# Order of the second layer norm's split, the third norm's rows, the first MLP products and the routed-row transpose in the steady batch loop

A Trainium2 kernel in raw Bass, reviewed for correctness before it was run.

## The reference

~~~python
import numpy as np
import jax
import jax.numpy as jnp
def _softmax(x, axis=-1):
    return jax.nn.softmax(x, axis=axis)
def _gelu(x):
    return jax.nn.gelu(x, approximate=True)
def _silu(x):
    return jax.nn.silu(x)
def _sigmoid(x):
    return jax.nn.sigmoid(x)
def _layernorm(x, axis=-1, eps=1e-05):
    m = jnp.mean(x, axis=axis, keepdims=True)
    v = jnp.var(x, axis=axis, keepdims=True)
    return (x - m) / jnp.sqrt(v + eps)
def _scatter_add(tgt, idx, src, axis=0):
    return tgt.at[idx].add(src)
def _segment_sum(src, seg, n):
    return jax.ops.segment_sum(src, seg, n)
kernel_name = 'mk_seq_postln_d1_jaxref_r4_b829c3'
def setup_inputs(seed: int=0):
    np.random.seed(seed)
    _w = jnp.asarray
    def _L0_attn_setup():
        import jax, jax.numpy as jnp
        import numpy as np
        B, N, D = (2, 1024, 256)
        DS = 256
        H = 1024
        EPS = 1e-05
        def _layernorm(x, w, b):
            mu = jnp.mean(x, axis=-1, keepdims=True)
            var = jnp.mean((x - mu) ** 2, axis=-1, keepdims=True)
            return (x - mu) * jax.lax.rsqrt(var + EPS) * w + b
        def _selective_scan(deltaA, deltaB_u):
            def step(h, inp):
                dA, dBu = inp
                h = dA * h + dBu
                return (h, h)
            h0 = jnp.zeros((deltaB_u.shape[0], deltaB_u.shape[2]), deltaB_u.dtype)
            _, ys = jax.lax.scan(step, h0, (jnp.swapaxes(deltaA, 0, 1), jnp.swapaxes(deltaB_u, 0, 1)))
            return jnp.swapaxes(ys, 0, 1)
        def _forward(x, norm1_w, norm1_b, gate_w, gate_b, state_w, state_b, out_w, out_b, norm2_w, norm2_b, mlp_w1, mlp_b1, mlp_w2, mlp_b2):
            xn = _layernorm(x, norm1_w, norm1_b)
            g = xn @ gate_w + gate_b
            gate, gate_gate = jnp.split(g, 2, axis=-1)
            gate = jax.nn.silu(gate)
            gate_gate = jax.nn.silu(gate_gate)
            u = xn * gate @ state_w + state_b
            Bm = gate_gate @ state_w + state_b
            delta = jax.nn.softplus(jnp.mean(xn @ state_w + state_b, axis=-1, keepdims=True))
            deltaA = jnp.exp(-delta)
            deltaB_u = delta * Bm * u
            y = _selective_scan(deltaA, deltaB_u)
            ssm_out = y @ out_w + out_b
            x = x + ssm_out
            x2 = _layernorm(x, norm2_w, norm2_b)
            mlp = jax.nn.gelu(x2 @ mlp_w1 + mlp_b1, approximate=False) @ mlp_w2 + mlp_b2
            return x + mlp
        key = jax.random.key(seed)
        ks = jax.random.split(key, 12)
        s = 0.02
        p = lambda k, shape: jax.random.normal(k, shape, jnp.float32) * s
        return {'x': jax.random.normal(ks[0], (B, N, D), jnp.float32), 'norm1_w': jnp.ones((D,), jnp.float32), 'norm1_b': jnp.zeros((D,), jnp.float32), 'gate_w': p(ks[1], (D, 2 * D)), 'gate_b': p(ks[2], (2 * D,)), 'state_w': p(ks[3], (D, DS)), 'state_b': p(ks[4], (DS,)), 'out_w': p(ks[5], (DS, D)), 'out_b': p(ks[6], (D,)), 'norm2_w': jnp.ones((D,), jnp.float32), 'norm2_b': jnp.zeros((D,), jnp.float32), 'mlp_w1': p(ks[7], (D, H)), 'mlp_b1': p(ks[8], (H,)), 'mlp_w2': p(ks[9], (H, D)), 'mlp_b2': p(ks[10], (D,))}
    _L0_attn_in = _L0_attn_setup()
    def _L0_ffn_setup():
        import jax, jax.numpy as jnp
        import numpy as np
        from jax.scipy.linalg import expm
        B, S, D, E, K, NROT = (2, 512, 256, 8, 2, 3)
        EPS = 1e-05
        def _gelu(x):
            return jax.nn.gelu(x, approximate=False)
        def _forward(x, ln_gamma, ln_beta, abel_w, abel_b, moe_gate_w, moe_gate_b, ew1, eb1, ew2, eb2, gens, gc_w, gc_b):
            residual = x
            mu = jnp.mean(x, axis=-1, keepdims=True)
            var = jnp.mean((x - mu) ** 2, axis=-1, keepdims=True)
            xn = (x - mu) * jax.lax.rsqrt(var + EPS) * ln_gamma + ln_beta
            abel_out = _gelu(xn @ abel_w + abel_b)
            logits = xn @ moe_gate_w + moe_gate_b
            topw, topi = jax.lax.top_k(logits, K)
            topw = jax.nn.softmax(topw, axis=-1)
            w_dense = jnp.sum(jax.nn.one_hot(topi, E, dtype=xn.dtype) * topw[..., None], axis=-2)
            h = _gelu(jnp.einsum('bsd,edh->ebsh', xn, ew1) + eb1[:, None, None, :])
            eo = jnp.einsum('ebsh,ehd->ebsd', h, ew2) + eb2[:, None, None, :]
            moe_out = jnp.einsum('ebsd,bse->bsd', eo, w_dense)
            for i in range(NROT):
                moe_out = moe_out @ expm(gens[i])
            combined = jnp.concatenate([abel_out, moe_out], axis=-1)
            gate = jax.nn.sigmoid(combined @ gc_w + gc_b)
            mixed = abel_out * (1.0 - gate) + moe_out * gate
            return residual + mixed
        key = jax.random.key(seed)
        ks = jax.random.split(key, 16)
        sc = 0.02
        x = jax.random.normal(ks[0], (B, S, D), jnp.float32)
        ln_gamma = 1.0 + sc * jax.random.normal(ks[1], (D,), jnp.float32)
        ln_beta = sc * jax.random.normal(ks[2], (D,), jnp.float32)
        abel_w = sc * jax.random.normal(ks[3], (D, D), jnp.float32)
        abel_b = sc * jax.random.normal(ks[4], (D,), jnp.float32)
        moe_gate_w = sc * jax.random.normal(ks[5], (D, E), jnp.float32)
        moe_gate_b = sc * jax.random.normal(ks[6], (E,), jnp.float32)
        ew1 = sc * jax.random.normal(ks[7], (E, D, 2 * D), jnp.float32)
        eb1 = sc * jax.random.normal(ks[8], (E, 2 * D), jnp.float32)
        ew2 = sc * jax.random.normal(ks[9], (E, 2 * D, D), jnp.float32)
        eb2 = sc * jax.random.normal(ks[10], (E, D), jnp.float32)
        g = sc * jax.random.normal(ks[11], (NROT, D, D), jnp.float32)
        gens = 0.5 * (g - jnp.swapaxes(g, -1, -2))
        gc_w = sc * jax.random.normal(ks[12], (2 * D, 1), jnp.float32)
        gc_b = sc * jax.random.normal(ks[13], (1,), jnp.float32)
        return dict(x=x, ln_gamma=ln_gamma, ln_beta=ln_beta, abel_w=abel_w, abel_b=abel_b, moe_gate_w=moe_gate_w, moe_gate_b=moe_gate_b, ew1=ew1, eb1=eb1, ew2=ew2, eb2=eb2, gens=gens, gc_w=gc_w, gc_b=gc_b)
    _L0_ffn_in = _L0_ffn_setup()
    _d = {'L0_attn_x': _L0_attn_in['x'], 'L0_attn_norm1_w': _L0_attn_in['norm1_w'], 'L0_attn_norm1_b': _L0_attn_in['norm1_b'], 'L0_attn_gate_w': _L0_attn_in['gate_w'], 'L0_attn_gate_b': _L0_attn_in['gate_b'], 'L0_attn_state_w': _L0_attn_in['state_w'], 'L0_attn_state_b': _L0_attn_in['state_b'], 'L0_attn_out_w': _L0_attn_in['out_w'], 'L0_attn_out_b': _L0_attn_in['out_b'], 'L0_attn_norm2_w': _L0_attn_in['norm2_w'], 'L0_attn_norm2_b': _L0_attn_in['norm2_b'], 'L0_attn_mlp_w1': _L0_attn_in['mlp_w1'], 'L0_attn_mlp_b1': _L0_attn_in['mlp_b1'], 'L0_attn_mlp_w2': _L0_attn_in['mlp_w2'], 'L0_attn_mlp_b2': _L0_attn_in['mlp_b2'], 'L0_ffn_ln_gamma': _L0_ffn_in['ln_gamma'], 'L0_ffn_ln_beta': _L0_ffn_in['ln_beta'], 'L0_ffn_abel_w': _L0_ffn_in['abel_w'], 'L0_ffn_abel_b': _L0_ffn_in['abel_b'], 'L0_ffn_moe_gate_w': _L0_ffn_in['moe_gate_w'], 'L0_ffn_moe_gate_b': _L0_ffn_in['moe_gate_b'], 'L0_ffn_ew1': _L0_ffn_in['ew1'], 'L0_ffn_eb1': _L0_ffn_in['eb1'], 'L0_ffn_ew2': _L0_ffn_in['ew2'], 'L0_ffn_eb2': _L0_ffn_in['eb2'], 'L0_ffn_gens': _L0_ffn_in['gens'], 'L0_ffn_gc_w': _L0_ffn_in['gc_w'], 'L0_ffn_gc_b': _L0_ffn_in['gc_b']}
    _x0 = _d['L0_attn_x']
    _d['L0_attn_x'] = jax.random.normal(jax.random.fold_in(jax.random.key(seed), 1), (8, 512, 256), dtype=_x0.dtype)
    del _x0
    return _d
def reference(L0_attn_x, L0_attn_norm1_w, L0_attn_norm1_b, L0_attn_gate_w, L0_attn_gate_b, L0_attn_state_w, L0_attn_state_b, L0_attn_out_w, L0_attn_out_b, L0_attn_norm2_w, L0_attn_norm2_b, L0_attn_mlp_w1, L0_attn_mlp_b1, L0_attn_mlp_w2, L0_attn_mlp_b2, L0_ffn_ln_gamma, L0_ffn_ln_beta, L0_ffn_abel_w, L0_ffn_abel_b, L0_ffn_moe_gate_w, L0_ffn_moe_gate_b, L0_ffn_ew1, L0_ffn_eb1, L0_ffn_ew2, L0_ffn_eb2, L0_ffn_gens, L0_ffn_gc_w, L0_ffn_gc_b):
    def _L0_attn_ref(x, norm1_w, norm1_b, gate_w, gate_b, state_w, state_b, out_w, out_b, norm2_w, norm2_b, mlp_w1, mlp_b1, mlp_w2, mlp_b2):
        import jax, jax.numpy as jnp
        import numpy as np
        B, N, D = (2, 1024, 256)
        DS = 256
        H = 1024
        EPS = 1e-05
        def _layernorm(x, w, b):
            mu = jnp.mean(x, axis=-1, keepdims=True)
            var = jnp.mean((x - mu) ** 2, axis=-1, keepdims=True)
            return (x - mu) * jax.lax.rsqrt(var + EPS) * w + b
        def _selective_scan(deltaA, deltaB_u):
            def step(h, inp):
                dA, dBu = inp
                h = dA * h + dBu
                return (h, h)
            h0 = jnp.zeros((deltaB_u.shape[0], deltaB_u.shape[2]), deltaB_u.dtype)
            _, ys = jax.lax.scan(step, h0, (jnp.swapaxes(deltaA, 0, 1), jnp.swapaxes(deltaB_u, 0, 1)))
            return jnp.swapaxes(ys, 0, 1)
        def _forward(x, norm1_w, norm1_b, gate_w, gate_b, state_w, state_b, out_w, out_b, norm2_w, norm2_b, mlp_w1, mlp_b1, mlp_w2, mlp_b2):
            xn = _layernorm(x, norm1_w, norm1_b)
            g = xn @ gate_w + gate_b
            gate, gate_gate = jnp.split(g, 2, axis=-1)
            gate = jax.nn.silu(gate)
            gate_gate = jax.nn.silu(gate_gate)
            u = xn * gate @ state_w + state_b
            Bm = gate_gate @ state_w + state_b
            delta = jax.nn.softplus(jnp.mean(xn @ state_w + state_b, axis=-1, keepdims=True))
            deltaA = jnp.exp(-delta)
            deltaB_u = delta * Bm * u
            y = _selective_scan(deltaA, deltaB_u)
            ssm_out = y @ out_w + out_b
            x = x + ssm_out
            x2 = _layernorm(x, norm2_w, norm2_b)
            mlp = jax.nn.gelu(x2 @ mlp_w1 + mlp_b1, approximate=False) @ mlp_w2 + mlp_b2
            return x + mlp
        return _forward(x, norm1_w, norm1_b, gate_w, gate_b, state_w, state_b, out_w, out_b, norm2_w, norm2_b, mlp_w1, mlp_b1, mlp_w2, mlp_b2)
    def _L0_ffn_ref(x, ln_gamma, ln_beta, abel_w, abel_b, moe_gate_w, moe_gate_b, ew1, eb1, ew2, eb2, gens, gc_w, gc_b):
        import jax, jax.numpy as jnp
        import numpy as np
        from jax.scipy.linalg import expm
        B, S, D, E, K, NROT = (2, 512, 256, 8, 2, 3)
        EPS = 1e-05
        def _gelu(x):
            return jax.nn.gelu(x, approximate=False)
        def _forward(x, ln_gamma, ln_beta, abel_w, abel_b, moe_gate_w, moe_gate_b, ew1, eb1, ew2, eb2, gens, gc_w, gc_b):
            residual = x
            mu = jnp.mean(x, axis=-1, keepdims=True)
            var = jnp.mean((x - mu) ** 2, axis=-1, keepdims=True)
            xn = (x - mu) * jax.lax.rsqrt(var + EPS) * ln_gamma + ln_beta
            abel_out = _gelu(xn @ abel_w + abel_b)
            logits = xn @ moe_gate_w + moe_gate_b
            topw, topi = jax.lax.top_k(logits, K)
            topw = jax.nn.softmax(topw, axis=-1)
            w_dense = jnp.sum(jax.nn.one_hot(topi, E, dtype=xn.dtype) * topw[..., None], axis=-2)
            h = _gelu(jnp.einsum('bsd,edh->ebsh', xn, ew1) + eb1[:, None, None, :])
            eo = jnp.einsum('ebsh,ehd->ebsd', h, ew2) + eb2[:, None, None, :]
            moe_out = jnp.einsum('ebsd,bse->bsd', eo, w_dense)
            for i in range(NROT):
                moe_out = moe_out @ expm(gens[i])
            combined = jnp.concatenate([abel_out, moe_out], axis=-1)
            gate = jax.nn.sigmoid(combined @ gc_w + gc_b)
            mixed = abel_out * (1.0 - gate) + moe_out * gate
            return residual + mixed
        return _forward(x, ln_gamma, ln_beta, abel_w, abel_b, moe_gate_w, moe_gate_b, ew1, eb1, ew2, eb2, gens, gc_w, gc_b)
    x = L0_attn_x
    x = _layernorm(x + _L0_attn_ref(x, L0_attn_norm1_w, L0_attn_norm1_b, L0_attn_gate_w, L0_attn_gate_b, L0_attn_state_w, L0_attn_state_b, L0_attn_out_w, L0_attn_out_b, L0_attn_norm2_w, L0_attn_norm2_b, L0_attn_mlp_w1, L0_attn_mlp_b1, L0_attn_mlp_w2, L0_attn_mlp_b2), axis=-1)
    x = _layernorm(x + _L0_ffn_ref(x, L0_ffn_ln_gamma, L0_ffn_ln_beta, L0_ffn_abel_w, L0_ffn_abel_b, L0_ffn_moe_gate_w, L0_ffn_moe_gate_b, L0_ffn_ew1, L0_ffn_eb1, L0_ffn_ew2, L0_ffn_eb2, L0_ffn_gens, L0_ffn_gc_w, L0_ffn_gc_b), axis=-1)
    return x
_drawn_inputs = setup_inputs
def setup_inputs(seed=0):
    import zlib
    import numpy as np
    out = dict(_drawn_inputs(seed))
    spreads = {'L0_attn_norm1_w': (1.0, 0.6),
     'L0_attn_norm1_b': (0.0, 0.8),
     'L0_attn_norm2_w': (1.0, 0.6),
     'L0_attn_norm2_b': (0.0, 2.0)}
    factors = {'L0_attn_gate_w': 8.0,
     'L0_attn_gate_b': 8.0,
     'L0_attn_state_w': 8.0,
     'L0_attn_state_b': 8.0,
     'L0_attn_out_w': 8.0,
     'L0_attn_out_b': 42.88,
     'L0_attn_mlp_b1': 64.0,
     'L0_attn_mlp_b2': 43.248,
     'L0_ffn_ln_gamma': 8.0,
     'L0_ffn_ln_beta': 8.0,
     'L0_ffn_abel_b': 8.0,
     'L0_ffn_moe_gate_w': 4.405,
     'L0_ffn_moe_gate_b': 8.0,
     'L0_ffn_ew1': 4.137,
     'L0_ffn_eb1': 8.0,
     'L0_ffn_ew2': 4.022,
     'L0_ffn_eb2': 33.488,
     'L0_ffn_gens': 8.0,
     'L0_ffn_gc_w': 8.0,
     'L0_attn_mlp_w1': 4.143,
     'L0_attn_mlp_w2': 4.326}
    for name, (base, spread) in spreads.items():
        noise = np.random.default_rng([zlib.crc32(name.encode()), seed]).standard_normal(out[name].shape)
        drawn = base * np.exp(spread * noise) if base else spread * noise
        out[name] = jnp.asarray(drawn.astype(out[name].dtype))
    for name, factor in factors.items():
        out[name] = (out[name] * factor).astype(out[name].dtype)
    return out
~~~

## The kernel before

This version passed the check below.

Parts that the change does not touch are left out, as marked.

~~~python
import concourse.bass as bass
from concourse import mybir
from contextlib import ExitStack
F32 = mybir.dt.float32
BF16 = mybir.dt.bfloat16
I32 = mybir.dt.int32
U32 = mybir.dt.uint32
ALU = mybir.AluOpType
ACT = mybir.ActivationFunctionType
AX = mybir.AxisListType
P = 128
BATCHES, TOKENS, D = 8, 512, 256
KC = D // P
TT = TOKENS // P
HID = 1024
HC = HID // P
EPS = 1e-5
NE, FE = 8, 512
FC = FE // P
NTILES = BATCHES * TT
SLOT = 256
ST = SLOT // P
QT = 2 * NTILES * P // SLOT + NE - 1
REGION = NTILES * P
HOME, FIRST, SECOND_W, MORE_W = D, D + 1, D + 2, D + 3
DG = D + 1
ROW = D + 8
TW = D + NE
NOWHERE = 1 << 20
# ... lines 30 to 43 left out
GENS = 3
SQ_MAX = 20
# ... lines 46 to 52 left out
def phase_a(nc, t, kept, scratch, added):
# ... lines 54 to 59 left out
    with ctx:
        def sb(name, shape, dt=F32):
            return ctx.enter_context(nc.sbuf_tensor(name, shape, dt))
        def pb(name, shape, dt=F32):
            return ctx.enter_context(nc.psum_tensor(name, shape, dt))
        used = []
        def sem(name):
            used.append(ctx.enter_context(nc.semaphore(name)))
# ... lines 68 to 82 left out
        state_b = sb("state_b", [P, KC])
        mlp_b1 = sb("mlp_b1", [P, HC])
        gc1_row = sb("gc1_row", [P, D])
        x1 = sb("x1", [P, TT, D])
# ... lines 87 to 92 left out
        mlp_w1 = sb("mlp_w1", [P, 2, KC, HID], BF16)
        mlp_w2 = sb("mlp_w2", [P, 2, HC, D], BF16)
        z1 = tokens_of(over_weights(TT * D))
        xn = chunks_of(over_weights(KC * TOKENS))
# ... lines 97 to 106 left out
        weights = [(gate_w, "gate_w", KC, 2 * D), (state_w, "state_w", KC, D), (out_w, "out_w", KC, D),
                   (mlp_w1, "mlp_w1", KC, HID), (mlp_w2, "mlp_w2", HC, D)]
        staged = sb("staged", [P, 2, TT * DG + TT * D])
        mean_full = z2[:, 0].rearrange("p (k n) -> p k n", k=KC)
# ... lines 111 to 132 left out
        HR = 4
        MAT = GENS * KC * D
        shared = sb("shared", [P, 6 * MAT])
        h_s = shared[:, 0:4096].bitcast(BF16).rearrange("p (s k n) -> p s k n", s=2, k=HC)
        hf = shared[:, 4096:6144].rearrange("p (k n) -> p k n", k=HR)
        v = shared[:, 6144:7168].rearrange("p (t d) -> p t d", t=TT)
# ... lines 139 to 146 left out
        COEFS = (C2 / C1, C1 / C3, C7 * C3 / C5, CY2, C3 * C5)
# ... lines 148 to 151 left out
        RAW = len(raw)
# ... lines 153 to 224 left out
        LAST = BATCHES - 1
        LAG = 2
# ... lines 227 to 411 left out
        def _(act):
# ... lines 413 to 498 left out
            def gelus(j, ks):
                for k in ks:
                    act.wait_ge(m_done, HC * j + k + 1)
                    wait(act, h_tail, HC * j + k + 1 - HR)
                    nc.scalar.activation(hf[:, k % HR], bank[5 + (2 + k) % 3][:, :], ACT.Gelu,
                                         bias=mlp_b1[:, k:k + 1]).then_inc(hf_r, 1)
                    act.wait_ge(hf_r, HC * j + k + 1)
                    nc.scalar.activation(h_s[:, 0, k], hf[:, k % HR], ACT.Copy).then_inc(h_head, 1)
            def y_heads(i):
# ... lines 508 to 523 left out
            for i in range(BATCHES):
# ... lines 525 to 532 left out
                if i > 0:
                    gelus(i - 1, range(0, 2))
                    if i >= LAG:
                        z4_heads(i - LAG)
                    gelus(i - 1, range(2, HC - 1))
                    if i >= LAG:
                        branch_gelus(i - LAG)
                    gelus(i - 1, (HC - 1,))
                else:
                    pair_copy(0)
# ... lines 543 to 556 left out
            z4_heads(LAST - 1)
            gelus(LAST, range(2, HC))
            branch_gelus(LAST - 1)
            gap_exps(LAST - 1)
# ... lines 561 to 569 left out
        def _(dve):
# ... lines 571 to 758 left out
            def norm2_rows(j):
                wait(dve, z2T_done, 2 * j)
                dve.wait_ge(rs2_r, j + 1)
                normalise(z2, x1, mv2, rs2, z2_r)
            def norm2_split(j):
                dve.wait_ge(xn2_r, 2 * j + 2)
                wait(dve, m_done, HC * j)
                split(xn2_s, xn2[:, :, :], xn2_head, xn2_tail, j)
            def gate_product(i):
# ... lines 768 to 782 left out
            def gelu_tail(j, k):
                dve.wait_ge(h_head, HC * j + k + 1)
                nc.vector.tensor_tensor(h_s[:, 1, k], hf[:, k % HR], h_s[:, 0, k], ALU.subtract).then_inc(h_tail, 1)
            def scans(i, j):
# ... lines 787 to 813 left out
                wait(dve, abx_r, TT * j)
                nc.vector.tensor_tensor(v[:, 2 * h:2 * h + 2], token_pair(6 + h), x_res[:, par, 2 * h:2 * h + 2],
                                        ALU.add).then_inc(v_r, 1)
            def norm3(j):
                dve.wait_ge(v_r, 2 * j + 2)
                stats(v, st3, st3_r, mv3, mv3_r, j)
                dve.wait_ge(mv3_r, TT * j + TT)
                wait(dve, rs3_r, j)
                nc.vector.tensor_scalar(ve3[:, 0], mv3[:, :, 1], 0.25, 0.25 * EPS, ALU.mult, ALU.add).then_inc(ve3_r, 1)
                nc.vector.tensor_scalar(ve3[:, 1], mv3[:, :, 1], 1.0 + EPS, EPS * EPS, ALU.mult, ALU.add)\
                    .then_inc(ve3_r, 1)
            def norm3_rows(j):
                wait(dve, sent[j % 2], 16 * 2 * TT * (j // 2))
                wait(dve, z4T_done, KC * (j - 1))
                dve.wait_ge(rs3_r, j + 1)
                normalise(rows[:, j % 2, :, 0:D], v, mv3, rs3[:, 1], z4_r)
            def z4_tails(j):
                for c in range(KC):
                    dve.wait_ge(z4T_head, KC * j + c + 1)
                    nc.vector.tensor_tensor(z4T_s[:, KC + c], bank[turn_banks(j)[c]][:, :], z4T_s[:, c], ALU.subtract)\
                        .then_inc(z4T_tail, 1)
            def logit_rows(j, beside=lambda n: None):
                for n in range(TT):
                    dve.wait_ge(gelu_r, TT * j + n + 1)
                    nc.vector.tensor_copy(logits[:, n], branch_bank(j, n)[:, D:TW]).then_inc(lg_r, 1)
                    beside(n)
                dve.wait_ge(lg_r, 2 * TT * j + TT)
                for n in range(TT):
                    nc.vector.tensor_tensor(logits[:, n], logits[:, n], branch_bank(j, n)[:, TW:TW + NE], ALU.add)\
                        .then_inc(lg_r, 1)
            def tops(j):
                dve.wait_ge(lg_r, 2 * TT * j + 2 * TT)
                mark(*[nc.vector.max(top[:, n], logits[:, n]) for n in range(TT)])
            def top_indices(j):
                after_mark()
                mark(*[nc.vector.max_index(topi[:, n], top[:, n], logits[:, n]) for n in range(TT)])
            def top_floats(j):
                after_mark()
                wait(dve, sent[j % 2], 16 * 2 * TT * (j // 2))
                nc.vector.tensor_copy(rows[:, j % 2, :, FIRST:FIRST + 1].bitcast(I32),
                                      topi[:, :, 0:1]).then_inc(first_r, 1)
                nc.vector.tensor_tensor(td[:, j * TT:(j + 1) * TT], top[:, :, 1], top[:, :, 0], ALU.subtract)\
                    .then_inc(gap_r, 1)
                mark(nc.vector.tensor_copy(topf[:, :, :].rearrange("p r n -> p n r"), topi[:, :, 0:2]))
            def one_hots(j):
                after_mark()
                mark(*[nc.vector.tensor_tensor(
                    oh[:, r, j % 2 * TT:j % 2 * TT + TT],
                    iota8[:, :].rearrange("p (a e) -> p a e", a=1).to_broadcast([P, TT, NE]),
                    topf[:, r].rearrange("p (n a) -> p n a", a=1).to_broadcast([P, TT, NE]), ALU.is_equal)
                    for r in range(2)])
            def picks(j):
                after_mark()
                wait(dve, rank_done, j)
                nc.vector.tensor_tensor(picked[:, :, :], oh[:, 0, j % 2 * TT:j % 2 * TT + TT], oh[:, 1, j % 2 * TT:j % 2 * TT + TT],
                                        ALU.add).then_inc(picked_r, 1)
            def count_on(j):
                dve.wait_ge(picked_r, j + 1)
                mark(nc.vector.reduce_sum(picked_sum[:, :], picked[:, :, :].rearrange("p n e -> p e n"), AX.X))
                after_mark()
                wait(dve, rank_done, j)
                nc.vector.tensor_tensor(seen[:, (j + 1) % 2], seen[:, j % 2], picked_sum[:, :], ALU.add)\
                    .then_inc(seen_r, 1)
            def places(j):
                dve.wait_ge(rank_done, j + 1)
                link(nc.vector.tensor_tensor(
                    prod[:, :, :, :].rearrange("p r n e -> p r (n e)"),
                    bank[3 if j == LAST else 4][:, 0:TT * NE].rearrange("p (a m) -> p a m", a=1).to_broadcast([P, 2, TT * NE]),
                    oh[:, :, j % 2 * TT:j % 2 * TT + TT].rearrange("p r n e -> p r (n e)"), ALU.mult))
                link(nc.vector.reduce_sum(posf[:, :, :].rearrange("p r n -> p (r n)"),
                                          prod[:, :, :, :].rearrange("p r n e -> p (r n) e"), AX.X))
                nc.vector.tensor_copy(pos[:, :, j * TT:(j + 1) * TT], posf[:, :, :]).then_inc(pos_r, 1)
            def dots(j, ns=range(TT)):
                wait(dve, part_r, TT * j)
                for n in ns:
                    dve.wait_ge(gelu_r, TT * j + n + 1)
                    nc.vector.scalar_tensor_tensor(scrap[:, n], abel[j % 2][:, n, 0:D], -1.0, gc1_row[:, :], ALU.mult,
                                                   ALU.mult, accum_out=abel[j % 2][:, n, D:DG]).then_inc(part_r, 1)
            def weigh(j):
                at = slice(j * TT, (j + 1) * TT)
                def tag(c):
                    return rows[:, j % 2, :, c]
                dve.wait_ge(gap_exp, j + 1)
                link(nc.vector.tensor_scalar(wv[:, :], td[:, at], 1.0, None, ALU.add))
                link(nc.vector.reciprocal(wv[:, :], wv[:, :]))
                wait(dve, sent[j % 2], 16 * 2 * TT * (j // 2))
                nc.vector.tensor_tensor(tag(SECOND_W), td[:, at], wv[:, :], ALU.mult).then_inc(weight_r, 1)
                dve.wait_ge(weight_r, 2 * j + 1)
                nc.vector.tensor_tensor(tag(MORE_W), wv[:, :], tag(SECOND_W), ALU.subtract).then_inc(weight_r, 1)
            def sums(j, ns=range(TT)):
                wait(dve, abx_stored, 16 * j)
                for n in ns:
                    nc.vector.scalar_tensor_tensor(abx[:, n], v[:, n], rs3[:, 0, n:n + 1], abel[j % 2][:, n, 0:D],
                                                   ALU.mult, ALU.add).then_inc(abx_r, 1)
            def routed(j, gj):
                for k in range(3):
                    gelu_tail(gj, k)
                if gj + 2 < BATCHES:
                    norm1_stats(gj + 2, gj % 2)
                gelu_tail(gj, 3)
                if j >= 0:
                    z4_tails(j)
                for k in range(4, HC - 2):
                    gelu_tail(gj, k)
                if gj + 2 < BATCHES:
                    norm1_rows(gj + 2, gj % 2)
                gelu_tail(gj, HC - 2)
                if j >= 0:
                    logit_rows(j)
                    tops(j)
                    top_indices(j)
                    top_floats(j)
                    one_hots(j)
                    picks(j)
                gelu_tail(gj, HC - 1)
                if j >= 0:
                    dots(j)
            for i in range(BATCHES):
                j = i - LAG
                gate_product(i)
                if j >= 0:
                    norm3_rows(j)
                if i > 0:
                    norm2_split(i - 1)
                gate_split(i)
                gate_tails(i)
                if i > 0:
                    routed(j, i - 1)
                else:
                    pair_sum()
                    norm1(1, 1)
                deltas(i)
                if i == 0:
                    token_weights()
                    weight_tails((3,))
                scans(i, j)
                if i == 0:
                    turn_matrix()
                if i < LAST:
                    norm1_split(i + 1)
                if i == 0:
                    weight_tails((4,))
                if i == 1:
                    turned_biases()
                if i == LAST:
                    w1_tails((0,))
                norm2(i)
                if i > 0:
                    branch_sum(i - 1, 1 - i % 2, 0)
                if j >= 0:
                    weigh(j)
                    places(j)
                    count_on(j)
                norm2_rows(i)
                if i == 0:
                    gate_column()
                if i > 0:
                    branch_sum(i - 1, 1 - i % 2, 1)
                    norm3(i - 1)
            def picked_of(j):
                tops(j)
                top_indices(j)
                top_floats(j)
                one_hots(j)
                picks(j)
            def dot_and_sum(n):
                dots(LAST, (n,))
                sums(LAST, (n,))
            norm2_split(LAST)
            norm3_rows(LAST - 1)
            w1_tails((1, 2))
            gelu_tail(LAST, 0)
            gelu_tail(LAST, 1)
            w1_tails((3,))
            gelu_tail(LAST, 2)
            gelu_tail(LAST, 3)
            z4_tails(LAST - 1)
            w1_tails((4,))
            gelu_tail(LAST, 4)
            gelu_tail(LAST, 5)
            w1_tails((5,))
            gelu_tail(LAST, 6)
            gelu_tail(LAST, 7)
            logit_rows(LAST - 1)
            picked_of(LAST - 1)
            dots(LAST - 1)
            sums(LAST - 1)
            weigh(LAST - 1)
            places(LAST - 1)
            count_on(LAST - 1)
            w1_tails((6,))
            branch_sum(LAST, LAST % 2, 0)
            w1_tails((7,))
            branch_sum(LAST, LAST % 2, 1)
            norm3(LAST)
            w2_tails((0,))
            norm3_rows(LAST)
            w2_tails((1,))
            z4_tails(LAST)
            w2_tails((2,))
            logit_rows(LAST, dot_and_sum)
            picked_of(LAST)
            count_on(LAST)
            weigh(LAST)
            places(LAST)
            w2_tails((3, 4))
            def each_tile(x):
                return x.rearrange("p (a e) -> p a e", a=1).to_broadcast([P, QT, NE])
            def each_query(x):
                return x.rearrange("p (q a) -> p q a", a=1).to_broadcast([P, QT, NE])
            dve.wait_ge(cnt_done, 1)
            link(nc.vector.tensor_copy(cnt[:, :], bank[2][:, 0:NE]),
                 nc.vector.tensor_scalar(first_row[:, :], iota8[:, :], float(REGION), None, ALU.mult))
            link(nc.vector.tensor_tensor(
                over[:, :, :], cnt[:, :].rearrange("p (e a) -> p e a", a=1).to_broadcast([P, NE, 16]),
                iota16[:, :].rearrange("p (a m) -> p a m", a=1).to_broadcast([P, NE, 16]), ALU.is_gt),
                nc.vector.tensor_scalar(last_row[:, :], cnt[:, :], -float(SLOT), 0.0, ALU.add, ALU.max))
            link(nc.vector.reduce_sum(ntile[:, :], over[:, :, :], AX.X),
                 nc.vector.tensor_tensor(last_row[:, :], last_row[:, :], first_row[:, :], ALU.add))
            link(nc.vector.tensor_tensor_scan(cumt[:, :], ones8[:, :], ntile[:, :], 0.0, ALU.mult, ALU.add))
            link(nc.vector.tensor_tensor(base[:, :], cumt[:, :], ntile[:, :], ALU.subtract),
                 nc.vector.tensor_tensor(below[:, :, :], each_tile(cumt[:, :]), each_query(iotaq[:, :]), ALU.is_le))
            link(nc.vector.reduce_sum(tef[:, :], below[:, :, :], AX.X),
                 nc.vector.scalar_tensor_tensor(first_row[:, :], base[:, :], -float(SLOT), first_row[:, :],
                                                ALU.mult, ALU.add))
            link(nc.vector.tensor_scalar(tef[:, :], tef[:, :], float(NE - 1), None, ALU.min))
            w2_tails((5,))
            link(nc.vector.tensor_copy(tile_expert[:, :], tef[:, :]),
                 nc.vector.tensor_tensor(below[:, :, :], each_tile(iota8[:, :]), each_query(tef[:, :]), ALU.is_equal))
            link(nc.vector.tensor_tensor(tprod[:, 0], below[:, :, :], each_tile(first_row[:, :]), ALU.mult),
                 nc.vector.tensor_tensor(tprod[:, 1], below[:, :, :], each_tile(last_row[:, :]), ALU.mult))
            link(nc.vector.reduce_sum(rowf[:, :], tprod[:, 0], AX.X),
                 nc.vector.reduce_sum(limit[:, :], tprod[:, 1], AX.X))
            link(nc.vector.scalar_tensor_tensor(rowf[:, :], iotaq[:, :], float(SLOT), rowf[:, :], ALU.mult, ALU.add))
            link(nc.vector.tensor_tensor(tile_row[:, :], rowf[:, :], limit[:, :], ALU.min),
                 nc.vector.tensor_tensor(shift[:, :], rowf[:, :], limit[:, :], ALU.subtract))
            link(nc.vector.tensor_tensor(
                again[:, :, :], iotap[:, :].rearrange("p (a s) -> p a s", a=1).to_broadcast([P, QT, ST]),
                shift[:, :].rearrange("p (q a) -> p q a", a=1).to_broadcast([P, QT, ST]), ALU.is_lt))
            link(nc.vector.tensor_scalar(nowhere[:, :, :], again[:, :, :], float(NOWHERE), None, ALU.mult))
            w2_tails(range(6, NE))
        @block.tensor
        def _(pe):
            pe.wait_ge(ident_done, 3)
# ... lines 1058 to 1093 left out
            def turn2(j):
                pe.wait_ge(z2_r, TT * j + TT)
                wait(pe, hf_r, HC * j)
                wait(pe, v_r, 2 * j - 1)
                if j == 0:
                    pe.wait_ge(bias_r, 1)
                turn(z2, (5, 6), z2T_done)
            def turn4(j, i):
# ... lines 1102 to 1108 left out
                turn(rows[:, j % 2], turn_banks(j), z4T_done)
            def mlp_up(j, ms):
                def up_bank(m):
                    return bank[5 + (2 + m) % 3][:, :]
# ... lines 1113 to 1125 left out
                for m in ms:
                    if m < 2:
                        continue
                    if m >= 3:
                        pe.wait_ge(hf_r, HC * j + m - 2)
                    split_product(nc, up_bank(m), weight(m), rows_of_step, KC).then_inc(m_done, 1)
            def states(i):
# ... lines 1133 to 1143 left out
            def mlp_down(j, halves):
                pe.wait_ge(h_tail, HC * j + HC)
                for h in halves:
                    for n in (2 * h, 2 * h + 1):
                        last = split_product(nc, token_pair(6 + h)[:, n % 2], lambda s, k: h_s[:, s, k, n * P:(n + 1) * P],
                                             lambda s, k: mlp_w2[:, s, k], HC)
                    last.then_inc(o_done, 1)
            def project(i):
# ... lines 1152 to 1194 left out
                        pe.wait_ge(u_r, 2 * LAST + 2)
                    out = branch_bank(j, n)
                    nc.tensor.matmul(out[:, 0:TW + NE], ones[0:2, :], bias2[:, :], start=True, stop=False)
                    for k in range(KC):
                        nc.tensor.matmul(out[:, 0:TW], z4T_s[:, k, at], tok_h[:, k, 0:TW], start=False, stop=False)
                        nc.tensor.matmul(out[:, 0:TW], z4T_s[:, k, at], tok_l[:, k], start=False, stop=False)
                    if n >= KC:
                        of_tails(n)
            def ranks(j):
                pe.wait_ge(picked_r, j + 1)
                wait(pe, seen_r, j)
                pe.wait_ge(rz_r, min(j + LAG, LAST) + 1)
                wait(pe, pos_r, j)
                if j == 0:
                    pe.wait_ge(const_r, 4 + NE + 5)
                if j == LAST:
                    pe.wait_ge(gelu_r, TT * BATCHES)
                out = bank[3 if j == LAST else 4][:, 0:TT * NE].rearrange("p (n e) -> p n e", e=NE)
                nc.tensor.matmul(out, tri[:, :], picked[:, :, :], start=True, stop=False)
                nc.tensor.matmul(out, ones[:, :],
                                 ebase[:, :].rearrange("p (a e) -> p a e", a=1).to_broadcast([P, TT, NE]),
                                 start=False, stop=False)
                for n in range(TT - 1):
                    nc.tensor.matmul(out[:, n + 1:TT], ones[:, :], picked[:, n:n + 1, :].to_broadcast([P, TT - 1 - n, NE]),
                                     start=False, stop=False)
                nc.tensor.matmul(out, ones[:, :], seen[:, j % 2:j % 2 + 1, :].to_broadcast([P, TT, NE]),
                                 start=False, stop=True).then_inc(rank_done, 1)
            def turned_biases():
                pe.wait_ge(turn_r, KC)
                pe.wait_ge(az_r, 2)
                pe.wait_ge(rz_r, 2)
                for k in range(KC):
                    last = nc.tensor.matmul(bank[4][0:NE, 0:DG], eb2t[:, k], turnmat[:, k], start=k == 0,
                                            stop=k == KC - 1)
                last.then_inc(eb_done, 1)
            def fold(e):
                pe.wait_ge(raw_in[(NE + e) % RAW], 16 * ((NE + e) // RAW) + 16)
                w2t = raw[(NE + e) % RAW]
                for c in range(FC):
                    m = FC * e + c
                    if m < 2:
                        pe.wait_ge(gelu_r, TT * (LAST - 1) + m + 1)
                        pe.wait_ge(lg_r, 2 * TT * LAST)
                    elif m == 2:
                        pe.wait_ge(hf_r, HC * BATCHES)
                    elif m == 3:
                        pe.wait_ge(pos_r, LAST)
                    if m < 4 * FC:
                        wait(pe, w2_tail, m - 3)
                    elif m >= 4 * FC + 2:
                        pe.wait_ge(w2_tail, m - 5)
                    for k in range(KC):
                        last = nc.tensor.matmul(fold_bank(m)[:, 0:DG], w2t[:, k * FE + c * P:k * FE + (c + 1) * P],
                                                turnmat[:, k], start=k == 0, stop=k == KC - 1)
                    last.then_inc(fold_done, 1)
            def turn_mat(src, b, done):
                for m in range(KC):
                    for k in range(KC):
                        last = nc.tensor.transpose(mat(b)[:, k, m * P:(m + 1) * P], src[:, m, k * P:(k + 1) * P],
                                                   ident[:, :])
                last.then_inc(done, 1)
            def product(lhsT, rhs, b, done):
                for m in range(KC):
                    for k in range(KC):
                        last = nc.tensor.matmul(mat(b)[:, m], lhsT[:, k, m * P:(m + 1) * P], rhs[:, k],
                                                start=k == 0, stop=k == KC - 1)
                last.then_inc(done, 1)
            def exponential_round(n, lhs, rhs, paired=False):
                for s in range(GENS):
                    if isinstance(n, int) and n == 0:
                        pe.wait_ge(gens_in, 16)
                    else:
                        pe.wait_ge(mat_r, n - GENS + s + 1)
                    turn_mat(lhs[:, s], s, turned)
                for s in range(GENS):
                    pe.wait_ge(aT_r, n + s + 1)
                    if paired:
                        pe.wait_ge(rhs_r, n - GENS + s + 1)
                    product(aT[:, s], rhs[:, s], GENS + s, prod_done)
            def first_pair():
                turn_mat(X[:, 0], 6, pair_turned)
            def first_product():
                pe.wait_ge(pair_r, 1)
                product(aT[:, 0], X[:, 1], 7, pair_done)
            def second_pair():
                pe.wait_ge(turnmat_r, 1)
                turn_mat(L[:, 0], 6, pair_turned)
            def second_product():
                pe.wait_ge(pair_r, 2)
                product(aT[:, 1], X[:, 2], 7, pair_done)
            exponential_round(0, A, A)
            exponential_round(GENS, A2, U, True)
            exponential_round(2 * GENS, L, U, True)
            turn1(0)
            pe.wait_ge(sq_r, 6)
            squarings = pe.value_load(sq_i[0:1, 0:1], min_val=1, max_val=SQ_MAX)
            with pe.Fori(0, squarings) as k:
                exponential_round(k * GENS + 3 * GENS, X, X)
            pe.wait_ge(mat_r, squarings * GENS + 3 * GENS)
            for i in range(BATCHES):
                j = i - LAG
                if i == 0:
                    pe.wait_ge(w_tail, 1)
                first_gates(i)
                if i == 1:
                    pe.wait_ge(turnmat_r, 2)
                if i > 0:
                    turn2(i - 1)
                gates(i, range(KC, 2 * KC))
                if i == 0:
                    pe.wait_ge(mean_done, 6)
                step_size(i)
                if i == 1:
                    pe.wait_ge(w_tail, len(weights))
                if i == 0:
                    first_pair()
                    token_bias()
                    first_product()
                    pe.wait_ge(w_tail, 2)
                else:
                    if j >= 0:
                        turn4(j, i)
                    mlp_up(i - 1, range(0, HC - 1))
                    if j >= 0:
                        branch(j, i)
                    mlp_up(i - 1, (HC - 1,))
                if i == 1:
                    turned_biases()
                states(i)
                if i > 0:
                    mlp_down(i - 1, (0,))
                if j >= 0:
                    ranks(j)
                if i == 0:
                    second_pair()
                if i < LAST:
                    turn1(i + 1)
                if i == 0:
                    second_product()
                    pe.wait_ge(w_tail, 3)
                project(i)
                if i > 0:
                    mlp_down(i - 1, (1,))
            turn2(LAST)
            mlp_up(LAST, range(0, 2))
            turn4(LAST - 1, BATCHES)
            mlp_up(LAST, range(2, HC))
            branch(LAST - 1, BATCHES)
            mlp_down(LAST, (0,))
            ranks(LAST - 1)
            mlp_down(LAST, (1,))
            fold(0)
            fold(1)
            turn4(LAST, BATCHES + 1)
            fold(2)
            branch(LAST, BATCHES + 1)
            fold(3)
            ranks(LAST)
            pe.wait_ge(seen_r, BATCHES)
            nc.tensor.matmul(bank[2][:, 0:NE], ones[:, :], seen[:, BATCHES % 2, :], start=True, stop=True)\
                .then_inc(cnt_done, 1)
            for e in range(4, NE):
                fold(e)
    numbers = sorted(s.num for s in used)
    nc.gpsimd.sem_clear(range(numbers[0], numbers[-1] + 1))
    nc.all_engine_barrier()
def moe(nc, t, scratch, added, out):
    keep = ExitStack()
    with keep:
        def ksb(name, shape, dt=F32):
            return keep.enter_context(nc.sbuf_tensor(name, shape, dt))
        ident = ksb("ident_b", [P, P])
        gamma, beta = ksb("gamma", [P, KC]), ksb("beta", [P, KC])
        tef = ksb("tef", [P, QT])
        tile_expert, tile_row = ksb("tile_expert", [P, QT], I32), ksb("tile_row", [P, QT], I32)
        nowhere = ksb("nowhere", [P, QT, ST])
        turnmat = ksb("turnmat", [P, KC, DG])
        words = ksb("words", [P, BATCHES * 2 * TT * DG])
        rows_of_experts = words[:, :].rearrange("p (b r t d) -> p b r t d", b=BATCHES, r=2, t=TT)
        W1 = NE * KC * FE
        w1_s = words[:, 0:W1].bitcast(BF16).rearrange("p (s n) -> p s n", s=2)
        w2_s = words[:, W1:W1 + NE * FC * DG].bitcast(BF16).rearrange("p (s n) -> p s n", s=2)
        ebias = ksb("ebias", [P, NE * DG])
        eb1 = ksb("eb1", [P, NE * FC])
        gc_b = ksb("gc_b", [P, 1])
        neg_half = ksb("neg_half", [P, 2 * TT])
        eps_t = ksb("eps_t", [P, TT])
        phase_a(nc, t, locals(), scratch, added)
        abx = ksb("abx_all", [P, BATCHES, TT, D])
        abel = ksb("abel_all", [P, BATCHES, TT, DG])
        experts(nc, locals(), scratch, out)
def experts(nc, kept, scratch, out):
    ident, w1_s, w2_s, eb1, ebias, abx, abel, tef, tile_expert, tile_row, nowhere = [kept[n] for n in (
        "ident", "w1_s", "w2_s", "eb1", "ebias", "abx", "abel", "tef", "tile_expert", "tile_row", "nowhere")]
    gamma, beta = kept["gamma"], kept["beta"]
    got, gc_b, neg_half, eps_t = [kept[n] for n in ("rows_of_experts", "gc_b", "neg_half", "eps_t")]
    MIX = 3
    zs_dram, ys_dram, ab_dram, abx_dram = [scratch[n] for n in ("zs", "ys", "abel", "abx")]
    ctx = ExitStack()
    with ctx:
        def sb(name, shape, dt=F32):
            return ctx.enter_context(nc.sbuf_tensor(name, shape, dt))
        def pb(name, shape, dt=F32):
            return ctx.enter_context(nc.psum_tensor(name, shape, dt))
        def sem(name):
            return ctx.enter_context(nc.semaphore(name))
        xr = sb("xr", [P, 4, ST, ROW])
        tile_f = sb("tile_f", [P, MIX * TT * D])
        hf = tile_f[:, 0:2 * FC * SLOT].rearrange("p (b c n) -> p b c n", b=2, c=FC)
        xe = tile_f[:, 2 * FC * SLOT:2 * (FC + KC) * SLOT].rearrange("p (b k n) -> p b k n", b=2, k=KC)
        mix = tile_f[:, :].rearrange("p (b t d) -> p b t d", b=MIX, t=TT)
        xe_s = sb("xe_s", [P, 2, 2 * KC, SLOT], BF16)
        is_first, more, at = sb("is_first", [P, 4, ST]), sb("more", [P, 4, ST]), sb("at_e", [P, 4, ST])
        weight = sb("weight", [P, 4, ST])
        place = sb("place", [P, 4, ST], U32)
        h_s = sb("h_s_e", [P, 2, 2, FC, SLOT], BF16)
        yb = sb("yb", [P, 2, ST, DG])
        ye = sb("ye", [P, 2, ST, DG])
        up_bank = [[pb(f"up{i}{j}", [P, 2, SLOT]) for j in range(2)] for i in range(2)]
        down_bank = [pb(f"down{n}", [P, 512]) for n in range(ST)]
        turn_bank = [pb(f"turn{i}", [P, KC, SLOT]) for i in range(2)]
        zs_in = [sem(f"e_zs_in{k}") for k in range(4)]
        xT_done, xe_r, xe_head, xe_tail = [sem(n) for n in ("e_xT_done", "e_xe_r", "e_xe_head", "e_xe_tail")]
        ys_out = [sem(f"e_ys_out{k}") for k in range(4)]
        abx_in = sem("e_abx_in")
        ye_seen, placed = sem("e_ye_seen"), sem("e_placed")
        first_r, more_r, weight_r, at_r, up_done, hf_r, h_head, h_tail, down_done, yb_r, ye_r = [sem(n) for n in (
            "e_first_r", "e_more_r", "e_weight_r", "e_at_r", "e_up_done", "e_hf_r", "e_h_head", "e_h_tail",
            "e_down_done", "e_yb_r", "e_ye_r")]
        diff = sb("diff", [P, 2, TT, DG])
        square = sb("square", [P, TT, D])
        gate = sb("gate_c", [P, BATCHES, TT])
        total, less_mean = sb("total", [P, 2, TT]), sb("less_mean", [P, 2, TT])
        spread, ve, rs = sb("spread", [P, 2, TT]), sb("ve_c", [P, 2, TT]), sb("rs_c", [P, 2, TT])
        shift = sb("shift", [P, 2, TT])
        got_in = [sem(f"c_got_in{k}") for k in range(BATCHES)]
        out_stored = sem("c_out_stored")
        both_r, diff_r, gate_r, mix_r, mean_r, spread_r, ve_r, rs_r, shift_r, res_r = [sem("c_" + n) for n in (
            "both_r", "diff_r", "gate_r", "mix_r", "mean_r", "spread_r", "ve_r", "rs_r", "shift_r", "res_r")]
        block = ctx.enter_context(nc.Block())
        def rows_of(dram, b):
            return dram[b].rearrange("(t p) d -> p t d", p=P)
        abx_flat = abx[:, :].rearrange("p b t d -> p (b t d)")
        abel_flat = abel[:, :].rearrange("p b t d -> p (b t d)")
        ys_v = ys_dram.rearrange("(r b t p) d -> r b p t d", r=2, b=BATCHES, p=P)
        TAIL = QT // 4 * 4
# ... lines 1441 to 1701 left out
def build(nc, t, out, scratch):
    with ExitStack() as ctx:
        added = [ctx.enter_context(nc.semaphore(n)) for n in ("xob_r", "xb2_r", "xres_r", "sent0", "sent1")]
        moe(nc, t, scratch, added, out)
def kernel(**inputs):
# ... lines 1707 to 1715 left out
    L, F = "L0_attn_", "L0_ffn_"
# ... lines 1717 to 1735 left out
    for name, x in laid.items():
        x = _np.ascontiguousarray(x)
        arrays["in_" + name] = x
        t[name] = nc.dram_tensor("in_" + name, x.shape, _mybir.dt.from_np(x.dtype), kind="ExternalInput").ap()
    out = nc.dram_tensor("out_0", (BATCHES, TOKENS, D), F32, kind="ExternalOutput").ap()
    scratch = {name: nc.dram_tensor("scratch_" + name, shape, dt, kind="Internal").ap() for name, shape, dt in (
# ... lines 1742 to 1747 left out
~~~

## The change

In each steady trip the MLP of batch i-1 and the routed branch of batch i-2 share the engines. The change lets VectorE make the bf16 halves of `xn2` for the MLP before it normalises the rows of the routed branch, and lets TensorE run the first two MLP products before the transpose `turn4`. ScalarE already takes `gelus(i - 1, range(0, 2))` before `z4_heads`, so the three engines then agree on one order. The code after the loop already uses that order for the last batches.

~~~diff
--- before.py
+++ after.py
@@ -930,12 +930,12 @@
                     dots(j)
             for i in range(BATCHES):
                 j = i - LAG
                 gate_product(i)
+                if i > 0:
+                    norm2_split(i - 1)
                 if j >= 0:
                     norm3_rows(j)
-                if i > 0:
-                    norm2_split(i - 1)
                 gate_split(i)
                 gate_tails(i)
                 if i > 0:
                     routed(j, i - 1)
@@ -1311,11 +1311,12 @@
                     token_bias()
                     first_product()
                     pe.wait_ge(w_tail, 2)
                 else:
+                    mlp_up(i - 1, range(0, 2))
                     if j >= 0:
                         turn4(j, i)
-                    mlp_up(i - 1, range(0, HC - 1))
+                    mlp_up(i - 1, range(2, HC - 1))
                     if j >= 0:
                         branch(j, i)
                     mlp_up(i - 1, (HC - 1,))
                 if i == 1:
~~~

## The check

The check is the build for the chip, then a run in the instruction-level simulator with its race detector on. The run must end, and the outputs must be finite and agree with the reference within bounds. The ways it can end:

A. it passes
B. a data race: two accesses to the same memory (SBUF, PSUM or DRAM) that nothing orders, a PSUM bank conflict among them
C. a semaphore race: a wait that different increments can meet, or an increment or clear that is not ordered with a wait and can change what the wait sees
D. deadlock or hang: instructions wait on each other for ever, whether the build finds the cycle, the simulator stops, or the run times out
E. NaN or inf turns up in an output or on the way
F. wrong values: finite, but they differ from the reference by more than the check allows
G. a read of memory that was never written or still holds another tile's data, or an access out of bounds
H. the build refuses the kernel: no space, an operand or instruction that the hardware rules do not allow, or a check of the builder such as low-precision accumulation
I. the chip stops the program with an error

## The review, before the run

**What moves.** On VectorE, `norm2_split(i - 1)` and `norm3_rows(j)` swap places. On TensorE, `mlp_up(i - 1, range(0, 2))` goes ahead of `turn4(j, i)`, and `range(2, HC - 1)` follows it. No count or wait value changes. Everything after both moved pieces has the same predecessors as before. `norm2_split`, products m=0 and m=1, and their two GELUs lose ordering.

**Deadlock.** Take trip i=7, j=5.
- `norm2_split(6)` waits for `xn2_r` ≥ 14 and `m_done` ≥ 48. The 48 are the products of batches 0 to 5, the last issued in trip 6. `xn2` comes from `turn2(6)`, which TensorE issues before either moved call and whose visible waits (`z2_r`, `hf_r`, `v_r`) belong to earlier trips.
- `norm3_rows(5)` waits for `sent[1]` ≥ 256, `z4T_done` ≥ 8 (`turn4` of batches 0 to 3, all earlier trips) and `rs3_r` ≥ 6 (fed by `norm3(5)` in trip 6). None needs anything from this trip's MLP.
- TensorE's m=0 and m=1 need the split, which now comes first. `turn4(5)` needs `z4_r`, which VectorE produces next, before `routed`.
- ScalarE's k=0 waits for `m_done` ≥ 49 and `h_tail` ≥ 45. `z4_heads(5)` then needs `turn4(5)`. `gelu_tail(6, 2)` needs GELU 2, behind `z4_heads`; `norm3_rows(5)` is already past on VectorE. No cycle appears.
- `turn4` cannot wait on work inside `routed`. In the old order it preceded m=0, on which `gelu_tail(gj, 0)` depends, so that would already have hung.

**PSUM banks.** `5 + (2 + m) % 3` gives m=0 bank 7, m=1 bank 5 and m=2 bank 6.
- Bank 5 held half of `turn2`. Its reader signals `xn2_r`, which VectorE awaits before the split that TensorE consumes.
- Bank 7 was last read by `branch_sum(i - 2, ..., 1)`. VectorE itself waits for that in `norm3` (`v_r` ≥ 2j+2) at the end of the previous trip, so the split's signal still carries the ordering without `norm3_rows`.
- `turn_banks(j)` is not shown. In the loop it cannot be 5, 6 or 7: `z4_tails` follows `gelu_tail(gj, 3)`, so products 0 to 3 must be written before its banks are free. The Trainium skill's page "PSUM — Partial Sum Buffer" makes a collision a matter of bank and quadrant, so early MLP products do not collide with the transpose.
- A later `turn4` only gains ordering against earlier bank users.

**SBUF buffers.**
- `xn2_s`: the previous reader is covered by `wait(dve, m_done, HC * j)`.
- `rows[:, j % 2]`: guarded by `sent` and `z4T_done`, unchanged.
- `hf`: a ring of 4, guarded by `h_tail`.
- `h_s[:, 0, k]`: read by the preceding `mlp_down`. The Trainium skill's TensorE page says matmuls complete in program order, and `m_done` comes after it.
- `v`: `norm3_rows(j)` still reads it before `branch_sum` overwrites it; `wait(dve, abx_r, TT * j)` stands.
- `h_s`, `hf` and `v` are disjoint slices of `shared`: 0–4096, 4096–6144 and 6144–7168.

**Split call.** The loop body skips `m < 2`, so products 0 and 1 are issued in an unshown block. The tail calls `mlp_up(LAST, range(0, 2))` and then `range(2, HC)` around `turn4`, and that passed. m=2 needs no `hf_r` wait because bank 6 was last used by `turn2`. m=3 waits for `hf_r` ≥ HC·j+1.

**First trips.** At i=1, j is -1, so neither `norm3_rows` nor `turn4` runs and the split call issues the same products in the same order. At i=2, the `sent` and `z4T_done` thresholds are at or below zero.

**Semaphores.** `m_done`, `xn2_head`, `z4_r` and `z4T_done` each keep the producer engine they had; no new increments exist.

**Numerics, shapes, space.** No operation, operand or allocation changes.

**Least trusted place.** The unshown waits of `turn4` and of the m=0/1 block in `mlp_up`: an ordering there might have leaned on `z4_r` in the loop only. The tail and trip i=1 run that block without `turn4` before it, which largely closes this.

A 0.92, B 0.03, C 0.01, D 0.02, E 0.003, F 0.007, G 0.005, H 0.003, I 0.002

Forecast: A

## The result

The version passed the check. It also gave the right result on a Trainium2 chip.

## An earlier try

An earlier version of this change failed with a data race:

~~~text
RaceCondition: Single-core race (core 0)
READ(xn2_s) without proper synchronization with prior op WRITE(xn2_s) which is DVE instruction #139, but this READ is only synchronized with DVE instructions through #133.
Prior Instruction I-1902 : DVE TensorCopy wait:S[xn2_r]>=2 out=[dt.bfloat16@xn2_s_set:[[2048, 128], [1, 1024]]] in=[dt.float32@shared_set+8192:[[9216, 128], [1, 1024]]]  update:S[xn2_head]++1
Current Instruction I-3947 :  PE Matmult out=[dt.float32@bank6_set:[[512, 128], [1, 512]]] in=[dt.bfloat16@xn2_s_set:[[2048, 128], [1, 512]], dt.bfloat16@mlp_w1_set+256:[[4096, 128], [1, 128]]] start_tensor_calc=True stop_tensor_calc=False tile_size=(128, 128) tile_position=(0, 0) 
~~~

From that version to this one:

~~~diff
--- before.py
+++ after.py
@@ -1306,21 +1306,21 @@
                 step_size(i)
                 if i == 1:
                     pe.wait_ge(w_tail, len(weights))
                 if i == 0:
                     first_pair()
                     token_bias()
                     first_product()
                     pe.wait_ge(w_tail, 2)
                 else:
+                    mlp_up(i - 1, range(0, 2))
                     if j >= 0:
-                        mlp_up(i - 1, range(0, 2))
-                    turn4(j, i)
+                        turn4(j, i)
                     mlp_up(i - 1, range(2, HC - 1))
                     if j >= 0:
                         branch(j, i)
                     mlp_up(i - 1, (HC - 1,))
                 if i == 1:
                     turned_biases()
                 states(i)
                 if i > 0:
                     mlp_down(i - 1, (0,))
~~~

## Which parts matter

Each of these was run through the same check:

- the change without its part at lines 934 to 937 (from `if j >= 0:`) of the kernel before: passed the check
- the change without its part at lines 1315 to 1317 (from `if j >= 0:`) of the kernel before: passed the check

## Why

The two moves keep every product, wait value and increment. What they change is the order inside VectorE's queue and inside TensorE's queue.

**The halves `xn2_s`.** This is the riskiest place, and the earlier try decides it. There `mlp_up(i - 1, range(0, 2))` stood under `if j >= 0:`, while `turn4(j, i)` stood outside it. In trip i=1, j is -1, so products 0 and 1 of batch 0 were skipped.

The race report fits that trip. Its write waits for `S[xn2_r]>=2`, which is `2 * j + 2` with batch 0, and `norm2_split(0)` is called at i=1. Its read goes to bank 6 with `mlp_w1_set+256`. Column 256 is 2·128, and 5 + (2 + 2) % 3 is 6, so the product is m=2.

In the visible loop m=2 has no wait at all: `if m >= 3:` starts the `hf_r` waits, and `if m < 2:` skips the first two. So the ordering after `xn2_head` must come from the left-out lines that issue products 0 and 1. With that call skipped, m=2 read `xn2_s` unordered. This version makes that call for every i > 0 and, of the two calls, puts only `turn4` under the guard. The skipped call would also have left `m_done` two short for batch 0; that consequence was not run.

**No cycle between the engines.** On VectorE, `norm2_split(i - 1)` and `norm3_rows(j)` both stand before `routed`. Neither has a wait on this trip's MLP products: `m_done` is asked for HC·(i - 1), the count of earlier batches, and `z4T_done` for KC·(j - 1).

Either order on VectorE therefore serves either order on TensorE. The two runs with one part left out confirm it, since each passed alone. The moves do not depend on each other for correctness.

**PSUM bank 7.** Product m=0 writes it, and in the code shown `branch_sum(i - 2, ..., 1)` of the previous trip read it last, taking `token_pair(7)` to be bank 7. That trip ends with `norm3(i - 2)`, whose `dve.wait_ge(v_r, 2 * j + 2)` waits for that sum. `norm2_split` comes later in the same queue, so its signal still carries the ordering without `norm3_rows` in between. Bank 5 was used by `turn2`, and `dve.wait_ge(xn2_r, 2 * j + 2)` covers its evacuation.

**The transpose's banks.** In the old order `turn4` came before products 0 to 3, which write banks 7, 5, 6 and 7. VectorE reads the transposed banks in `z4_tails`, after `gelu_tail(gj, 3)`. In a version that passed, those banks cannot be 5 to 7, so running two products earlier does not touch them.

**ScalarE.** It already runs `gelus(i - 1, range(0, 2))` before `z4_heads(i - LAG)`. TensorE's new order matches it, and the code after the loop uses the same order.

**Not settled.** The waits of `turn4`, the body of `z4_heads` and the m < 2 block are left out, so what they wait for is inferred. In the earlier try `turn4(-1, 1)` stands ahead of the reported read in TensorE's queue; the report names a single race, so what that stray call would have led to is unknown. No timing is shown, so whether the reorder saves time is open.

## On a chip

A simulator pass alone leaves open whether the real engines' timing exposes an ordering that the detector missed, and the PSUM skill page says that a real bank collision can end in an error status, in wrong data, or in both. Here the result states that a Trainium2 chip also gave the right result. No timing on a chip is shown.

## The review in hindsight

The forecast of A was right. The deciding step was the account of the two queues: neither moved VectorE call waits for this trip's MLP, and `turn4` cannot wait on work inside `routed`. The two runs with one part left out agree with this.

The review also checked the trip where the earlier try failed: "At i=1, j is -1, so neither `norm3_rows` nor `turn4` runs and the split call issues the same products in the same order." That is the guard placement the earlier try had wrong. The review named the unshown waits of `turn4` and of the m=0/1 block as the least trusted place. The race report shows that product m=2 has no ordering on `xn2_s` when that block is skipped.

The review's support for that place is of unequal strength: "The tail and trip i=1 run that block without `turn4` before it, which largely closes this." At i=1 no `branch_sum` has yet read bank 7, so that trip cannot test reuse of the bank after one. The calls after the loop are the better evidence, because there products 0 and 1 of the last batch also precede `turn4`, with bank 7 already used. The review's own argument through `norm3` and `v_r` closes the point in any case.

## What to carry to other kernels

When a call is split or moved, find which of its pieces carries the semaphore waits; later pieces may have none and rely on an earlier piece of the same queue having run. Check every trip in which a guard such as `if j >= 0:` is false, the first trips above all, and make sure the guard covers each call that needs it and no other. When two engines are reordered together, trace each order alone against the other engine's old order, to see whether the moves depend on each other.
